# Graph attention layer with layer norm, edge-weighted mask, output projection and residual

A Trainium2 kernel in raw Bass, and a series of changes to it. Each change is traced through the code, then its result is given.

The kernel normalises three 128-row tiles of x, applies ReLU and transposes them through PSUM. Its projections use 56 weight slabs, streamed through a three-deep `raw` buffer and, for most of them, a four-deep ring of `w_hi`/`w_lo` pairs. Each fp32 operand is split into a high part, written mostly by ScalarE, and a low part, written by VectorE or GpSimd, and TensorE mostly sums three products per pair of operands. GpSimd scatters edge values into DRAM cells that become the attention mask; scores, softmax and head values then run by head pairs, and the output projection is added to x plus `bo` and stored in seven pieces. Every engine runs its own instruction stream, and counted semaphores such as `tile_hi`, `v2_lo`, `slab_used` and `out_done` are what order accesses to SBUF and to the eight PSUM banks.

## The inputs

The reference program's inputs, by name, type and shape:

~~~text
x: float32 [384, 1024]
src: int32 [6528]
dst: int32 [6528]
edge_type_5: int32 [6528]
L0_gnn_edge_type_weights: float32 [4]
L0_gnn_wq: float32 [1024, 1024]
L0_gnn_bq: float32 [1024]
L0_gnn_wk: float32 [1024, 1024]
L0_gnn_bk: float32 [1024]
L0_gnn_wv: float32 [1024, 1024]
L0_gnn_bv: float32 [1024]
L0_gnn_wiq: float32 [1024, 1024]
L0_gnn_biq: float32 [1024]
L0_gnn_wik: float32 [1024, 1024]
L0_gnn_bik: float32 [1024]
L0_gnn_wiv: float32 [1024, 1024]
L0_gnn_biv: float32 [1024]
L0_gnn_wo: float32 [1024, 1024]
L0_gnn_bo: float32 [1024]
~~~

## The kernel

This version passes the check below. Parts that the changes do not touch are left out, as marked.

~~~python
from contextlib import ExitStack
import numpy as np
import concourse.bass as bass
from concourse import mybir
F32 = mybir.dt.float32
F32R = mybir.dt.float32r
F16 = mybir.dt.float16
BF16 = mybir.dt.bfloat16
I32 = mybir.dt.int32
ALU = mybir.AluOpType
ACT = mybir.ActivationFunctionType
P = 128
N = 384
F = 1024
H = 16
D = F // H
NT = N // P
KT = F // P
PAIRS = H // 2
E = 6528
ET = E // P
EG = 4
GROUPS = -(-ET // EG)
DST_ROW = 64
NW = 3 + 3 + 1
SLABS = NW * KT
HALF = 512
GS = F // HALF
KS = KT // GS
RAW = 3
RING = 4
AHEAD = RING - 1
EPS = 1e-5
LOW = -3.0e38
SCALE = 1.0 / float(np.sqrt(D))
UNWRITTEN = -1.0
assert SCALE == 0.125 and H * D == F and ET * P == E
V0, VV0, Q0, QK0, O0 = 0, KT, 2 * KT, 4 * KT, 6 * KT
BQ, BK, BV, BIQ, BIK, BIV = (n * KT for n in range(6))
WARM = [18, 3, 0]
UNITS_FROM = 2
STEPS = 3 * KT
FIRST_STEPS = 20
ROW_BLOCKS = N // D
CHAIN = (NT + ET) // 2
LATE = CHAIN - NT
UNIT_ORDER = [6, 0, 7, 1, 8, 2, 9, 3, 10, 4, 11, 5, 12]
assert 2 * CHAIN == NT + ET and LATE == 6 * EG and sorted(UNIT_ORDER) == list(range(GROUPS))
LO_ALL = QK0 + 2 + AHEAD
SLABS_OF_STEP = [((37 + 2 * j,), (38 + 2 * j,)) for j in range(PAIRS - 1)]
LAST_SLABS = [51, 52, 53, 54, 55]
assert [s for step in SLABS_OF_STEP for part in step for s in part] + LAST_SLABS == list(range(LO_ALL, SLABS))
def tiles_of(group):
    return range(group * EG, min((group + 1) * EG, ET))
def gat_kernel(nc, slabs, x, edge_cols, edge_rows, edge_weights, biases, bo, out):
    with ExitStack() as ctx:
        def sb(name, shape, dt):
            return ctx.enter_context(nc.sbuf_tensor(name, shape, dt))
        def sem(name):
            return ctx.enter_context(nc.semaphore(name))
# ... lines 61 to 113 left out
        def prob_part(c):
            return prob_flat[:, c * NT * N:(c + 1) * NT * N].rearrange("p (t n) -> p t n", n=N)
# ... lines 116 to 122 left out
        cells = [nc.dram_tensor(f"cells{c}", (N * N + P, 1), F32) for c in range(2)]
        key_rows = nc.dram_tensor("key_rows", (1, E), F32)
        def key_copy(pos):
            (flat, first), n = [
                (prob_flat, 27), (prob_flat, 31), (spare, 0), (work, 0), (work, 4), (work, 8), (prob_flat, 19),
                (prob_flat, 23), (prob_flat, 3), (prob_flat, 7), (prob_flat, 11), (prob_flat, 15), (prob_flat, 0)
            ][pos], len(tiles_of(UNIT_ORDER[pos])) * P
            return flat[:, first * P:first * P + n]
        def cell_rows(c):
            return cells[c][0:N * N, :].rearrange("(t p n) a -> p t (n a)", p=P, n=N)
        banks = ctx.enter_context(nc.psum_tensor("banks", [P, 8, HALF], F32))
        bank = [banks[:, i, :] for i in range(8)]
        h_bank = bank[0:6] + bank[7:8]
        tile_bank = bank[6:8]
        v2_bank = [bank[3:6], bank[0:3]]
        cut = HALF + HALF // 2
        out_pieces = [(0, n, slice(0, HALF), bank[b][:, :]) for n, b in enumerate((4, 5, 2))]
        out_pieces += [(1, n, slice(HALF, F), bank[b][:, :]) for n, b in enumerate((3, 0))]
        out_pieces += [(1, 2, slice(HALF, cut), bank[1][:, 0:cut - HALF]), (1, 2, slice(cut, F), bank[6][:, 0:F - cut])]
        edges_in, rows_in, small_in, y_in = sem("edges_in"), sem("rows_in"), sem("small_in"), sem("y_in")
        ew_in = sem("ew_in")
        x_in = [[sem(f"x_in{t}_{b}") for b in range(2)] for t in range(NT)]
        slab_in = [sem(f"slab_in{r}") for r in range(RAW)]
        const_step, iota_ok, above_ok = sem("const_step"), sem("iota_ok"), sem("above_ok")
        dump_ok, ident_ok, fill_ok = sem("dump_ok"), sem("ident_ok"), sem("fill_ok")
        edge_step, rows_ok, key_row_ok, keys_out, later_ok, value_ok = (
# ... lines 149 to 152 left out
        scattered = [sem(f"scattered{c}") for c in range(2)]
        mask_in = sem("mask_in")
        sp_step, sp_in, sp_exp, sp_ln, sp_ok = sem("sp_step"), sem("sp_in"), sem("sp_exp"), sem("sp_ln"), sem("sp_ok")
        mask_step, mask_ok = sem("mask_step"), sem("mask_ok")
        stats_step, stats_agg, eps_ok, rstd_ok, shift_ok, h_ok = (
            sem("stats_step"), sem("stats_agg"), sem("eps_ok"), sem("rstd_ok"), sem("shift_ok"), sem("h_ok"))
        h_step, h_last_ok = sem("h_step"), sem("h_last_ok")
        h_turned, h_hi, h_lo = sem("h_turned"), sem("h_hi"), sem("h_lo")
        half_hi, half_lo, early_hi, second_lo = sem("half_hi"), sem("half_lo"), sem("early_hi"), sem("second_lo")
        second_hi = sem("second_hi")
        slab_hi, slab_lo, slab_lo_dve, slab_used = sem("slab_hi"), sem("slab_lo"), sem("slab_lo_dve"), sem("slab_used")
        tile_hi, tile_lo, bias_ok = sem("tile_hi"), sem("tile_lo"), sem("bias_ok")
        v2_done, v2_hi, v2_lo = sem("v2_done"), sem("v2_hi"), sem("v2_lo")
        score_done, masked = sem("score_done"), sem("masked")
        exp_done, inv_ok, prob_ok = sem("exp_done"), sem("inv_ok"), sem("prob_ok")
        pt_done, pt_done_high = sem("pt_done"), sem("pt_done_high")
        pt_hi_ok, pt_lo_ok = sem("pt_hi_ok"), sem("pt_lo_ok")
        head_done, half_ok, head_sum, head_hi, head_lo = (
            sem("head_done"), sem("half_ok"), sem("head_sum"), sem("head_hi"), sem("head_lo"))
        y_ok, out_done, out_ok, stored = sem("y_ok"), sem("out_done"), sem("out_ok"), sem("stored")
        halves_done = sem("halves_done")
        def h_turned_at(k, t):
            return h_bank[k][:, t * P:(t + 1) * P] if k < KT - 1 else bank[t][:, N:N + P]
        def h_all(k):
            return h_bank[k][:, 0:N] if k < KT - 1 else banks[:, 0:NT, N:N + P]
        def as_turned(a, k):
            return a[:, k, :] if k < KT - 1 else a[:, k, :].rearrange("p (t m) -> p t m", m=P)
        def score_place(n):
            return (0, 2, 0)[n]
        def head_bank(pair):
            return bank[6:8] if pair < PAIRS - 1 else bank[0:2]
        def turn_place(pair, m):
            return (6, 2, 0)[m] if pair < PAIRS - 2 else (2, 0, 2)[m]
        def in_blocks(a):
            return a.rearrange("p (b d) -> p b d", d=D)
        def prob_chunk(j, n, x):
            return prob[:, j % 2, n, :, x, :]
        def turned(pair, m):
            at = turn_place(pair, m)
            return banks[:, at:at + 2, 0:2 * NT * D].rearrange("p x (n d) -> p n x d", d=D)
        def as_turned_probs(pt, m):
            return pt[:, 2 * m:2 * m + 2, :].rearrange("p b (n x d) -> p (b n) x d", x=2, d=D)
        block = ctx.enter_context(nc.Block())
        def tile_place(t):
            if t < KT:
                return b_hi[:, t, :], b_lo[:, t, :], bias[:, BV + t:BV + t + 1], tile_bank[t % 2]
            if t < 3 * KT:
                j = t - KT
                hi, lo = (b_hi, b_lo) if j < KT else (c_hi, c_lo)
                return hi[:, j % KT, :], lo[:, j % KT, :], bias_qk[:, j // 2, j % 2:j % 2 + 1], tile_bank[t % 2]
            pair, x = (t - 3 * KT) // 2, t % 2
            hi, lo, b = [(q2_hi, q2_lo, BIQ), (k2_hi, k2_lo, BIK)][x]
            return hi[:, :], lo[:, :], bias[:, b + pair:b + pair + 1], bank[pair_place(pair) + x]
        def pair_place(pair):
            return 6 if pair == 1 else 4
        def slabs_done(t):
            return t + 1 if t < KT else t + KT + 1 if t < 3 * KT else QK0 + 2 * ((t - 3 * KT) // 2 + 1)
        def slab_loads(s):
            if Q0 <= s < QK0:
                return [(raw[:, s % RAW, :], slabs[Q0 + (s - Q0) // 2 + KT * (s % 2)])]
            if QK0 <= s < O0:
                first, half = s - s % 2, slice(s % 2 * D, (s % 2 + 1) * D)
                return [(raw[rows_of(x)[0], s % RAW, :], slabs[first + x, half, :]) for x in range(2)]
            return [(raw[:, s % RAW, :], slabs[s])]
        def loads_through(s):
            return sum(len(slab_loads(r)) for r in range(s % RAW, s + 1, RAW))
        def raw_place(s):
            if Q0 <= s < QK0:
                return raw[:, s % RAW, :].rearrange("p (k a d) -> p a k d", a=2, d=D)
            return raw[:, s % RAW, :]
# ... lines 223 to 233 left out
        def used_place(s):
            return (w_hi[:, s % RING, :], w_lo[:, s % RING, :]) if Q0 <= s < QK0 else split_place(s)
        def last_of(s):
            return s + 1 - s % 2 if Q0 <= s < QK0 else s
        def wait_split_place(eng, s):
            if s >= O0 + KS:
                eng.wait_ge(slab_used, O0)
            elif s >= RING:
                eng.wait_ge(slab_used, last_of(s) - RING + 1)
        def lo_by_vector(s):
            return 2 <= s < LO_ALL
        def lo_count(s):
            return sum(lo_by_vector(r) == lo_by_vector(s) for r in range(s + 1))
        def wait_lo(eng, s):
            eng.wait_ge(slab_lo_dve if lo_by_vector(s) else slab_lo, lo_count(s))
        def pairs_of(g):
            return slice(g * PAIRS // GS, (g + 1) * PAIRS // GS)
        def v2_from(g, t, half, x):
            part, _ = rows_of(half)
            return v2_bank[g][t][part, :].rearrange("p (a b d) -> p a b d", b=2, d=D)[:, :, x, :]
        def chunk_at(j, n, x):
            return 6 * j + 2 * n + x
        def turn_at(pair, m):
            return NT * pair + m
        def rows_of(h):
            own = (h % 2) * D
            return slice(own, own + D), slice(D - own, 2 * D - own)
        @block.sync
        def _(sp_eng):
            for t in range(NT):
                sp_eng.dma_start(x_sb[:, t, 0:HALF], x[t * P:(t + 1) * P, 0:HALF]).then_inc(x_in[t][0], 16)
            def load_keys(pos):
                unit = UNIT_ORDER[pos]
                part = key_rows[0:1, unit * EG * P:(unit * EG + len(tiles_of(unit))) * P]
                sp_eng.dma_start(key_copy(pos), part.to_broadcast([P, len(tiles_of(unit)) * P])).then_inc(
                    keys_in[pos], 16)
            for s in range(SLABS):
                if s >= RAW:
                    wait_lo(sp_eng, s - RAW)
                    if s == RAW:
                        sp_eng.wait_ge(half_lo, 1)
                if s == 0:
                    sp_eng.wait_ge(x_in[0][0], 16)
                for into, source in slab_loads(s):
                    sp_eng.dma_start(into, source).then_inc(slab_in[s % RAW], 16)
                if s == 1:
                    sp_eng.dma_start(ew[:], edge_weights.rearrange("(a n) -> a n", a=1).to_broadcast([P, 4])).then_inc(
                        ew_in, 16)
                    sp_eng.dma_start(bias[:], biases).then_inc(small_in, 16)
                    for i in range(2):
                        sp_eng.dma_start(rows_i[:, i, :], edge_rows[i * DST_ROW:i * DST_ROW + ET, :]).then_inc(rows_in, 16)
                    sp_eng.dma_start(cols_i[:], edge_cols).then_inc(edges_in, 16)
                if s == 2:
                    for c in range(2):
                        sp_eng.wait_ge(fill_ok, c + 1)
                        sp_eng.dma_start(cell_rows(c), prob_part(c)).then_inc(filled, 16)
                if s == 4:
                    sp_eng.wait_ge(key_row_ok, 1)
                    sp_eng.dma_start(key_rows[0, :].rearrange("(t e) -> t e", e=P), key_row).then_inc(keys_out, 16)
                if 6 <= s < 4 + GROUPS:
                    if s == 6:
                        sp_eng.wait_ge(keys_out, 16)
                    elif s == 10:
                        sp_eng.wait_ge(filled, 32)
                    if s < 8:
                        load_keys(2 * (s - 6))
                        load_keys(2 * (s - 6) + 1)
                    else:
                        load_keys(s - 4)
                if s == Q0 + 2:
                    sp_eng.wait_ge(h_turned, KT)
                    sp_eng.wait_ge(later_ok, 3 * EG)
                    for t in range(NT):
                        sp_eng.dma_start(y[:, t, :], x[t * P:(t + 1) * P, :]).then_inc(y_in, 16)
                    sp_eng.dma_start(bo_sb, bo.rearrange("(a n) -> a n", a=1).to_broadcast([P, F])).then_inc(y_in, 16)
            for i, (_, n, cols_out, _) in enumerate(out_pieces):
                sp_eng.wait_ge(out_ok, i + 1)
                sp_eng.dma_start(out[n * P:(n + 1) * P, cols_out], y[:, n, cols_out]).then_inc(stored, 16)
            sp_eng.wait_ge(stored, 16 * len(out_pieces))
        @block.gpsimd
        def _(pool):
# ... lines 315 to 329 left out
            for c in range(2):
                nc.gpsimd.memset(prob_part(c), (LOW, UNWRITTEN)[c]).then_inc(fill_ok, 1)
            for t in range(NT):
                pool.wait_ge(stats_step, 2 * t + 1)
                left_sum = stats[:, t, 0, 2:3]
                nc.gpsimd.tensor_scalar(left_sum, left_sum, EPS * F, 0.0, ALU.add, ALU.add).then_inc(eps_ok, 1)
                pool.wait_ge(stats_agg, t + 1)
                nc.gpsimd.tensor_tensor(rstd[:, t:t + 1], mean_var[:, t, 1:2], minus_half[:, 0:1],
                                        ALU.pow).then_inc(rstd_ok, 1)
            def split_lo(s):
                hi, lo = split_place(s)
                if s == 1:
                    pool.wait_ge(second_hi, 1)
                    nc.gpsimd.tensor_tensor(lo[:, 0:HALF], raw[:, s, 0:HALF], hi[:, 0:HALF].bitcast(F32),
                                            ALU.subtract).then_inc(second_lo, 1)
                    pool.wait_ge(slab_hi, 1)
                    nc.gpsimd.tensor_tensor(lo[:, HALF:F], raw[:, s, HALF:F], hi[:, HALF:F].bitcast(F32),
                                            ALU.subtract).then_inc(slab_lo, 1)
                    return
                pool.wait_ge(slab_hi, s)
                nc.gpsimd.tensor_tensor(lo, raw[:, s % RAW, :], hi.bitcast(F32), ALU.subtract).then_inc(slab_lo, 1)
            def pair_lo_part(pair):
                pool.wait_ge(head_hi, pair + 1)
                nc.gpsimd.tensor_tensor(a_lo[:, pair, :], head_out, a_hi[:, pair, :].bitcast(F32),
                                        ALU.subtract).then_inc(head_lo, 1)
            pool.wait_ge(early_hi, 1)
            nc.gpsimd.tensor_tensor(w_lo[:, 0, HALF:F], raw[:, 0, HALF:F], w_hi[:, 0, HALF:F].bitcast(F32),
                                    ALU.subtract).then_inc(slab_lo, 1)
            def scatter(i, c):
                if i == 0:
                    pool.wait_ge(filled, 32)
                    pool.wait_ge(sp_ok, 1)
                    pool.wait_ge(dump_ok, 1 + NT)
                else:
                    pool.wait_ge(scattered[c], 16 * i)
                if c == 0 and i < NT:
                    nc.gpsimd.indirect_dma_start(
# ... lines 367 to 369 left out
                t = i - NT if c == 0 else LATE + i
                pool.wait_ge(value_ok, 1)
                pool.wait_ge(cell_ok, UNIT_ORDER.index(t // EG) + 1)
                nc.gpsimd.indirect_dma_start(
                    out=cells[c][:, :], out_offset=bass.IndirectOffsetOnAxis(ap=cell[:, t:t + 1], axis=0),
                    in_=value[:, t:t + 1], in_offset=None).then_inc(scattered[c], 16)
            split_lo(1)
            pool.wait_ge(rows_in, 32)
            nc.gpsimd.tensor_copy(rows, rows_i).then_inc(rows_ok, 1)
            pool.wait_ge(rows_ok, 1)
            nc.gpsimd.tensor_scalar(key_row, rows[:, 0, :], float(N), 0.0, ALU.mult, ALU.add).then_inc(rows_ok, 1)
            pool.wait_ge(rows_ok, 2)
            nc.gpsimd.tensor_tensor(key_row, key_row, rows[:, 1, :], ALU.add).then_inc(key_row_ok, 1)
# ... lines 383 to 389 left out
            def norm_part(j, n):
                for x in range(2):
                    c = 2 * n + x
                    pool.wait_ge(inv_ok, 3 * j + n + 1)
                    nc.gpsimd.tensor_scalar(prob_chunk(j, n, x), prob_chunk(j, n, x),
                                            row_inv[:, j % 2, c:c + 1], 1.0, ALU.mult, ALU.mult).then_inc(prob_ok, 1)
# ... lines 396 to 413 left out
        def _(act):
            def split_hi(s):
                act.wait_ge(slab_in[s % RAW], 16 * loads_through(s))
                wait_split_place(act, s)
                nc.scalar.activation(split_place(s)[0], raw_place(s), ACT.Copy).then_inc(slab_hi, 1)
            def tile_hi_part(t):
                hi, _, b, psum = tile_place(t)
                act.wait_ge(slab_used, slabs_done(t))
                if t == KT:
                    act.wait_ge(bias_ok, 4)
                nc.scalar.activation(hi, psum[:, 0:N], ACT.Identity, bias=b).then_inc(tile_hi, 1)
            def bias_parts():
                for x, b in enumerate((BQ, BK)):
                    own, _ = rows_of(x)
                    for half in range(2):
                        part, _ = rows_of(half)
                        nc.scalar.activation(bias_qk[own, :, half], bias[part, b:b + KT], ACT.Copy).then_inc(bias_ok, 1)
            def v2_hi_part(g, ts):
                for t in ts:
                    if t < NT - 1:
                        act.wait_ge(v2_done, g * (NT - 1) + t + 1)
                    else:
                        act.wait_ge(slab_used, VV0 + (g + 1) * KS)
                    for half in range(2):
                        for x in range(2):
                            own, _ = rows_of(x)
                            nc.scalar.activation(v2[own, 2 * t + half, pairs_of(g), x, :], v2_from(g, t, half, x),
                                                 ACT.Copy).then_inc(v2_hi, 1)
            def first_slab_hi():
                half = slice(0, HALF)
                act.wait_ge(slab_in[0], 16)
                nc.scalar.activation(w_hi[:, 0, half], raw[:, 0, half], ACT.Copy).then_inc(half_hi, 1)
            def scale_last(part):
                nc.scalar.activation(x_sb[:, NT - 1, part], x_sb[:, NT - 1, part], ACT.Copy,
                                     scale=rstd[:, NT - 1:NT]).then_inc(h_ok, 1)
            for t in range(NT):
                act.dma_start(x_sb[:, t, HALF:F], x[t * P:(t + 1) * P, HALF:F]).then_inc(x_in[t][1], 16)
            for t in range(NT):
                if t == NT - 1:
                    first_slab_hi()
                if t < NT - 1:
                    act.wait_ge(shift_ok, t + 1)
                    nc.scalar.activation(x_sb[:, t, :], x_sb[:, t, :], ACT.Relu, scale=rstd[:, t:t + 1],
                                         bias=shift[:, t:t + 1]).then_inc(h_ok, 1)
                else:
                    act.wait_ge(h_step, 1)
                    act.wait_ge(rstd_ok, NT)
                    for part in (slice(0, P), slice(P, HALF)):
                        scale_last(part)
            for k in range(KT):
                if k == KT - 1:
                    act.wait_ge(h_lo, NT)
                act.wait_ge(h_turned, 1 if k == 0 else min(k + 1 + KT // 2, KT))
                nc.scalar.activation(as_turned(a_hi, k), h_all(k), ACT.Copy).then_inc(h_hi, 1)
                if k == KT - 3:
                    act.wait_ge(slab_in[1], 16)
                    nc.scalar.activation(w_hi[:, 1, 0:HALF], raw[:, 1, 0:HALF], ACT.Copy).then_inc(second_hi, 1)
            nc.scalar.activation(w_hi[:, 1, HALF:F], raw[:, 1, HALF:F], ACT.Copy).then_inc(slab_hi, 1)
            for s in range(2, AHEAD):
                split_hi(s)
            act.wait_ge(sp_in, 1)
            nc.scalar.activation(sp[:, 2, :], sp[:, 1, :], ACT.Exp).then_inc(sp_exp, 1)
            act.wait_ge(small_in, 16)
            for s in range(QK0 + 2):
                if s < 2:
# ... lines 479 to 482 left out
                if s < VV0:
                    if s >= 2:
                        tile_hi_part(s)
                    if s == 0:
                        act.wait_ge(sp_exp, 1)
                        nc.scalar.activation(sp[:, 3, :], sp[:, 2, :], ACT.Ln, bias=1.0).then_inc(sp_ln, 1)
                    if s == 2:
                        act.wait_ge(sp_ln, 1)
                        nc.scalar.activation(sp[:, 2, 0:3], minus_half[:], ACT.Exp).then_inc(sp_exp, 1)
                elif s < Q0:
                    if s == VV0:
                        bias_parts()
                    if s == VV0 + KS - 1:
                        v2_hi_part(0, range(NT))
                elif s < QK0:
                    if s == Q0:
                        v2_hi_part(1, range(2))
                    if s % 2 == 0:
                        tile_hi_part(s - KT)
                    if s == Q0 + 1:
                        v2_hi_part(1, [2])
                elif s == QK0 + 1:
                    for second_of in range(2):
                        tile_hi_part(3 * KT + second_of)
            def pair_hi_part(pair):
                act.wait_ge(head_sum, 2 * pair + 2)
                nc.scalar.activation(a_hi[:, pair, :], head_out, ACT.Copy).then_inc(head_hi, 1)
            def exp_part(j, n):
                for x in range(2):
                    c = 2 * n + x
                    act.wait_ge(masked, chunk_at(j, n, x) + 1)
                    nc.scalar.activation(prob_chunk(j, n, x), prob_chunk(j, n, x), ACT.Exp, scale=-1.0,
                                         bias=neg_max[:, j % 2, c:c + 1],
                                         accum_out=row_sum[:, j % 2, c:c + 1]).then_inc(exp_done, 1)
            def pt_hi_part(pair, m):
                both = pair * ROW_BLOCKS + 2 * m + 2
                act.wait_ge(pt_done, both)
                act.wait_ge(pt_done_high, both)
                if pair >= 1:
                    act.wait_ge(head_done, pair)
                nc.scalar.activation(as_turned_probs(pt_hi, m), turned(pair, m), ACT.Copy).then_inc(pt_hi_ok, 1)
            def half_part(pair):
                act.wait_ge(head_done, pair + 1)
                b = BIV + pair
                for x in range(2):
# ... lines 528 to 567 left out
        def _(dve):
# ... lines 569 to 579 left out
            def edge_sign():
                dve.wait_ge(ew_in, 16)
                nc.vector.tensor_scalar(sp[:, 0, :], ew[:], -1.0, None, ALU.mult).then_inc(sp_step, 1)
                nc.vector.tensor_scalar(sp[:, 4, :], ew[:], 0.0, None, ALU.max).then_inc(sp_step, 1)
                dve.wait_ge(sp_step, 1)
                nc.vector.tensor_tensor(sp[:, 1, :], sp[:, 0, :], ew[:], ALU.min).then_inc(sp_in, 1)
            def shift_part(t):
                dve.wait_ge(rstd_ok, t + 1)
                nc.vector.scalar_tensor_tensor(shift[:, t:t + 1], mean_var[:, t, 0:1], -1.0, rstd[:, t:t + 1],
                                               op0=ALU.mult, op1=ALU.mult).then_inc(shift_ok, 1)
# ... lines 590 to 600 left out
            def edge_unit_cells(pos):
# ... lines 602 to 606 left out
                dve.wait_ge(live_ok, pos + 1)
                nc.vector.tensor_tensor(cell[:, a:b], live[:, a:b], dump[:, a:b], ALU.add).then_inc(cell_ok, 1)
            def edge_unit(pos):
                edge_unit_later(pos)
                edge_unit_cells(pos)
            def edge_values():
                dve.wait_ge(sp_ln, 1)
                dve.wait_ge(sp_step, 2)
                nc.vector.tensor_tensor(sp[:, 0, :], sp[:, 3, :], sp[:, 4, :], ALU.add).then_inc(sp_step, 1)
                dve.wait_ge(sp_step, 3)
                nc.vector.tensor_scalar(sp[:, 1, :], sp[:, 0, :], 1.0 / SCALE, None, ALU.mult).then_inc(sp_ok, 1)
# ... lines 618 to 620 left out
                for c in range(1, 4):
# ... lines 622 to 625 left out
                    dve.wait_ge(value_step, 2 * c)
                    nc.vector.tensor_tensor(into[:, :], live[:], last, ALU.add).then_inc(
                        value_step if c < 3 else value_ok, 1)
                dve.wait_ge(value_ok, 1)
            for t in range(NT):
                for b in range(2):
                    dve.wait_ge(x_in[t][b], 16)
                    nc.vector.bn_stats(stats[:, t, b, :], x_sb[:, t, b * HALF:(b + 1) * HALF]).then_inc(stats_step, 1)
                    if t >= 1 and b == 0:
                        shift_part(t - 1)
                dve.wait_ge(stats_step, 2 * (t + 1))
                dve.wait_ge(eps_ok, t + 1)
                nc.vector.bn_aggr(mean_var[:, t, :], stats[:, t, :, :]).then_inc(stats_agg, 1)
            dve.wait_ge(stats_agg, NT)
            for b in range(2):
                h_last = x_sb[:, NT - 1, b * HALF:(b + 1) * HALF]
                nc.vector.tensor_scalar(h_last, h_last, mean_var[:, NT - 1, 0:1], 0.0, ALU.subtract,
                                        ALU.max).then_inc(h_step, 1)
            dve.wait_ge(rstd_ok, NT)
            dve.wait_ge(h_step, 2)
            nc.vector.tensor_scalar(h_last, h_last, rstd[:, NT - 1:NT], None, ALU.mult).then_inc(h_last_ok, 1)
            dve.wait_ge(half_hi, 1)
            nc.vector.tensor_tensor(w_lo[:, 0, 0:HALF], raw[:, 0, 0:HALF], w_hi[:, 0, 0:HALF].bitcast(F32),
                                    ALU.subtract).then_inc(half_lo, 1)
            dve.wait_ge(slab_in[0], 16)
            nc.vector.tensor_copy(w_hi[:, 0, HALF:F], raw[:, 0, HALF:F]).then_inc(early_hi, 1)
            def tile_lo_part(t):
                hi, lo, b, psum = tile_place(t)
                dve.wait_ge(tile_hi, t + 1)
                nc.vector.scalar_tensor_tensor(lo, psum[:, 0:N], b, hi.bitcast(F32),
                                               op0=ALU.add, op1=ALU.subtract).then_inc(tile_lo, 1)
            def v2_lo_part(g, ts):
                for t in ts:
                    dve.wait_ge(v2_hi, 4 * (g * NT + t + 1))
                    for half in range(2):
                        for x in range(2):
                            own, _ = rows_of(x)
                            nc.vector.tensor_tensor(v2[own, 2 * t + half, pairs_of(g), 1 - x, :], v2_from(g, t, half, x),
                                                    v2[own, 2 * t + half, pairs_of(g), x, :].bitcast(F32),
                                                    ALU.subtract).then_inc(v2_lo, 1)
            def pair_lo_part(pair):
                dve.wait_ge(head_hi, pair + 1)
                nc.vector.tensor_tensor(a_lo[:, pair, :], head_out, a_hi[:, pair, :].bitcast(F32),
                                        ALU.subtract).then_inc(head_lo, 1)
            def split_lo(s):
                dve.wait_ge(slab_hi, s)
                hi, lo = split_place(s)
                nc.vector.tensor_tensor(lo, raw_place(s), hi.bitcast(F32), ALU.subtract).then_inc(slab_lo_dve, 1)
            def build_mask():
                dve.wait_ge(mask_in, 32)
                nc.vector.scalar_tensor_tensor(mask_part, mask_late, 0.0, mask, op0=ALU.is_lt,
                                               op1=ALU.mult).then_inc(mask_step, 1)
                dve.wait_ge(mask_step, 1)
                nc.vector.scalar_tensor_tensor(mask, mask_late, 0.0, mask_part, op0=ALU.max,
                                               op1=ALU.add).then_inc(mask_ok, 1)
            for k in range(KT):
                dve.wait_ge(h_hi, k + 1)
                nc.vector.tensor_tensor(as_turned(a_lo, k), h_all(k), as_turned(a_hi, k).bitcast(F32),
                                        ALU.subtract).then_inc(h_lo, 1)
            edge_sign()
            for s in range(2, AHEAD):
                split_lo(s)
            for s in range(QK0 + 2):
# ... lines 689 to 702 left out
                elif s < Q0:
                    if s < UNITS_FROM + GROUPS:
                        edge_unit(s - UNITS_FROM)
                    if s == VV0 + KS - 1:
                        v2_lo_part(0, range(NT))
                elif s < QK0:
                    if s == Q0:
                        v2_lo_part(1, range(2))
                    if s % 2 == 0:
                        tile_lo_part(s - KT)
                    if s == Q0 + 1:
                        v2_lo_part(1, [2])
                elif s == QK0:
                    build_mask()
                else:
                    for second_of in range(2):
                        tile_lo_part(3 * KT + second_of)
            def max_part(j, n):
# ... lines 721 to 731 left out
            def inv_part(j, n):
                dve.wait_ge(exp_done, chunk_at(j, n, 1) + 1)
                nc.vector.reciprocal(row_inv[:, j % 2, 2 * n:2 * n + 2],
                                     row_sum[:, j % 2, 2 * n:2 * n + 2]).then_inc(inv_ok, 1)
            def pt_lo_part(pair, m):
                dve.wait_ge(pt_hi_ok, turn_at(pair, m) + 1)
                nc.vector.tensor_tensor(as_turned_probs(pt_lo, m), turned(pair, m),
                                        as_turned_probs(pt_hi, m).bitcast(F32), ALU.subtract).then_inc(pt_lo_ok, 1)
            def head_part(pair):
                for x in range(2):
# ... lines 742 to 747 left out
            def y_part(t):
                dve.wait_ge(y_in, 16 * (NT + 1))
                nc.vector.tensor_tensor(y[:, t, :], y[:, t, :], bo_sb, ALU.add).then_inc(y_ok, 1)
# ... lines 751 to 785 left out
            pair_lo_part(last - 1)
            head_part(last)
            pair_lo_part(last)
            dve.wait_ge(y_ok, NT)
            for i, (_, n, cols_out, psum) in enumerate(out_pieces):
                dve.wait_ge(out_done, i + 1)
                nc.vector.tensor_tensor(y[:, n, cols_out], psum, y[:, n, cols_out], ALU.add).then_inc(out_ok, 1)
        @block.tensor
        def _(pe):
            def products(psum, w, a, first, last):
                nc.tensor.matmul(psum, w[0], a[0], start=first, stop=False)
                nc.tensor.matmul(psum, w[1], a[0], start=False, stop=False)
                return nc.tensor.matmul(psum, w[0], a[1], start=False, stop=last)
            def split_slab(s):
                wait_lo(pe, last_of(s))
                return used_place(s)
            def tile(t, a_h, a_l, ks=range(KT)):
# ... lines 803 to 816 left out
                if k == KT - 1:
                    mm.then_inc(slab_used, 1)
            def moving(s, base, a_h, a_l, banks, done):
                hi, lo = split_slab(s)
# ... lines 821 to 831 left out
            def warm(n):
                for _ in range(n):
                    nc.tensor.matmul(tile_bank[0][:, 0:N], above[:], iota[:], start=True, stop=True)
            def turn_h(k, t):
                mm = nc.tensor.transpose(h_turned_at(k, t), x_sb[:, t, k * P:(k + 1) * P], ident[:])
                if t == NT - 1:
                    mm.then_inc(h_turned, 1)
# ... lines 839 to 848 left out
            turn_h(0, NT - 1)
            pe.wait_ge(h_last_ok, 1)
            for k in range(KT // 2, KT):
                turn_h(k, NT - 1)
# ... lines 853 to 855 left out
            def first_tile():
                hi, lo = split_place(0)
                psum = tile_place(0)[3]
                def low_part(k):
                    pe.wait_ge(h_lo, k + 1)
                    return nc.tensor.matmul(psum[:, 0:N], hi[:, k * P:(k + 1) * P], a_lo[:, k, :], start=False,
                                            stop=(k == KT - 1))
                pe.wait_ge(half_hi, 1)
                for k in range(KT):
                    c = slice(k * P, (k + 1) * P)
                    pe.wait_ge(h_hi, k + 1)
                    if k == KT // 2:
                        wait_lo(pe, 0)
                    nc.tensor.matmul(psum[:, 0:N], hi[:, c], a_hi[:, k, :], start=(k == 0), stop=False)
                    if k == 0:
                        pe.wait_ge(half_lo, 1)
                    nc.tensor.matmul(psum[:, 0:N], lo[:, c], a_hi[:, k, :], start=False, stop=False)
                    if k >= 2:
# ... lines 874 to 880 left out
            for s in range(VV0, Q0):
                if s - VV0 < KS:
                    pe.wait_ge(tile_lo, (s - VV0 + 1) * GS)
                moving(s, VV0, b_hi, b_lo, v2_bank, v2_done)
            for t in range(KT, 3 * KT):
                tile(t, a_hi, a_lo)
            def pair_steps(pair, first, end):
                if first == 0:
                    pe.wait_ge(v2_lo, 4 * GS * NT)
                    if pair >= 1:
                        pe.wait_ge(tile_lo, 3 * KT + (0, 0, 2, 6)[pair] if pair < 4 else 3 * KT + 2 * pair)
                for step in range(first, end):
                    half, k, p = step // STEPS, step % STEPS // 3, step % 3
# ... lines 894 to 903 left out
                                              a[own, block_at % KT, :], start=(step == 0), stop=(step == 2 * STEPS - 1))
                    if step % STEPS == STEPS - 1:
                        mm.then_inc(slab_used, 1)
            def scores(j, n):
                m, at = slice(n * P, (n + 1) * P), score_place(n)
                if n == 0:
                    pe.wait_ge(tile_lo, 3 * KT + 2 * (j + 1))
                if n == 2:
                    pe.wait_ge(masked, chunk_at(j, 0, 1) + 1)
                elif j >= 2:
                    pe.wait_ge(pt_lo_ok, turn_at(j - 2, (2, 1)[n]) + 1)
                elif j == 1:
                    pe.wait_ge(masked, chunk_at(0, (2, 1)[n], 1) + 1)
                for p, (q, k) in enumerate(((q2_hi, k2_hi), (q2_hi, k2_lo), (q2_lo, k2_hi))):
                    for x in range(2):
                        own, _ = rows_of(x)
                        mm = nc.tensor.matmul(bank[at + x][:, 0:N], q[own, m], k[own, :],
                                              start=(p == 0), stop=(p == 2))
                        if p == 2:
                            mm.then_inc(score_done, 1)
            def turn(pair, m):
                at, j = turn_place(pair, m), pair + 1
# ... lines 926 to 949 left out
            def pair_values(pair):
# ... lines 951 to 957 left out
                for i, (b, p) in enumerate(order):
                    pe.wait_ge((pt_hi_ok, pt_lo_ok)[p], turn_at(pair, b // 2) + 1)
                    for x in range(2):
                        own, _ = rows_of(x)
                        w = v2[own, b, pair, :, :].rearrange("p c d -> p (c d)")
                        mm = nc.tensor.matmul(head_bank(pair)[x][:, 0:N], w, (pt_hi, pt_lo)[p][own, b, :],
                                              start=(i == 0), stop=(i == len(order) - 1))
                mm.then_inc(head_done, 1)
            def out_part(piece, ks):
                g, n, cols_out, psum = out_pieces[piece]
                m = slice(n * P, (n + 1) * P)
                for k in ks:
                    s, b = O0 + g * KS + k // GS, k % GS
                    pe.wait_ge(head_lo, k + 1)
                    hi, lo = split_slab(s)
                    start = b * HALF - g * HALF
                    c = slice(cols_out.start + start, cols_out.stop + start)
                    mm = products(psum, (a_hi[:, k, m], a_lo[:, k, m]), (hi[:, c], lo[:, c]),
                                  k == 0, k == KT - 1)
                if k == KT - 1:
                    mm.then_inc(out_done, 1)
            def out_halves(visit, ks, swap):
                if visit >= 1:
                    pe.wait_ge(halves_done, 2 * visit)
                for k in ks:
                    hi, lo = split_slab(O0 + k // GS)
                    pe.wait_ge(head_lo, k + 1)
                    c = slice(k % GS * HALF, (k % GS + 1) * HALF)
                    for p, (a, w) in enumerate(((a_hi, hi), (a_hi, lo), (a_lo, hi))):
                        for x in range(2):
                            own, _ = rows_of(x)
                            piece = (x + swap) % 2
                            m = slice(piece * P, (piece + 1) * P)
                            mm = nc.tensor.matmul(out_pieces[piece][3], a[own, k, m], w[own, c],
                                                  start=(visit == 0 and k == 0 and p == 0), stop=False)
                            if k == ks[-1] and p == 2:
                                mm.then_inc(halves_done, 1)
            pair_steps(0, 0, 2 * STEPS)
            pair_steps(1, 0, FIRST_STEPS)
# ... lines 997 to 1035 left out
            out_part(2, range(0, 6))
            for n in range(3):
                out_part(n, [6])
            out_part(3, range(0, 7))
            for piece in range(4):
                out_part(piece, [KT - 1])
            for piece in range(4, 7):
                out_part(piece, range(0, KT))
def kernel(x, src, dst, edge_type_5, L0_gnn_edge_type_weights, L0_gnn_wq, L0_gnn_bq, L0_gnn_wk, L0_gnn_bk,
           L0_gnn_wv, L0_gnn_bv, L0_gnn_wiq, L0_gnn_biq, L0_gnn_wik, L0_gnn_bik, L0_gnn_wiv, L0_gnn_biv,
           L0_gnn_wo, L0_gnn_bo):
    import concourse.bacc as bacc
    from concourse.bass_utils import run_bass_kernel_spmd
    def stay(w):
        return np.asarray(w).reshape(KT, P, KT, P).transpose(0, 3, 2, 1).reshape(KT, P, F)
    def move(w):
        return np.asarray(w).reshape(GS, HALF, KS, GS, P).transpose(0, 2, 4, 3, 1).reshape(KT, P, F)
    second = np.stack([stay(L0_gnn_wiq), stay(L0_gnn_wik)], axis=1).reshape(2 * KT, P, F)
    slabs = np.concatenate([stay(L0_gnn_wv), move(L0_gnn_wiv), stay(L0_gnn_wq), stay(L0_gnn_wk), second,
                            move(L0_gnn_wo)])
    edges = [np.asarray(a).reshape(ET, P) for a in (src, dst, edge_type_5)]
    rows = np.zeros((P, P), edges[0].dtype)
    rows[0:ET], rows[DST_ROW:DST_ROW + ET] = edges[0], edges[1]
    biases = np.concatenate([np.asarray(b).reshape(KT, P) for b in (
        L0_gnn_bq, L0_gnn_bk, L0_gnn_bv, L0_gnn_biq, L0_gnn_bik, L0_gnn_biv)]).T
    arrays = {
        "in_slabs": slabs, "in_x": np.asarray(x), "in_edge_cols": np.stack(edges).transpose(2, 0, 1),
        "in_edge_rows": rows, "in_edge_weights": np.asarray(L0_gnn_edge_type_weights), "in_biases": biases,
        "in_bo": np.asarray(L0_gnn_bo),
    }
    arrays = {name: np.ascontiguousarray(a) for name, a in arrays.items()}
    nc = bacc.Bacc("TRN2", target_bir_lowering=False, num_devices=1)
    args = [nc.dram_tensor(name, a.shape, mybir.dt.from_np(a.dtype), kind="ExternalInput").ap()
            for name, a in arrays.items()]
    out = nc.dram_tensor("out_y", (N, F), F32, kind="ExternalOutput").ap()
    gat_kernel(nc, *args, out)
    return run_bass_kernel_spmd(nc, [arrays], core_ids=[0]).results[0]["out_y"]
~~~

## The check

Each version is built for the chip and then run in the instruction-level simulator with its race detector on. The run must end, and the outputs must be finite and agree with the reference within bounds. A version can fail by a data race (a PSUM bank conflict among them), a semaphore race, a deadlock, NaN or inf, wrong values, a read of memory that it has not written, or a refusal by the build. The simulator fills memory that was never written with NaN and refuses most reads of bytes that still belong to an earlier tile.

## Change 1, to the kernel above

This one passes the check and is taken as given; a later change starts from it.

~~~diff
--- before.py
+++ after.py
@@ -706,12 +706,10 @@
                     if s == VV0 + KS - 1:
                         v2_lo_part(0, range(NT))
                 elif s < QK0:
-                    if s == Q0:
-                        v2_lo_part(1, range(2))
                     if s % 2 == 0:
                         tile_lo_part(s - KT)
-                    if s == Q0 + 1:
-                        v2_lo_part(1, [2])
+                    if s < Q0 + NT:
+                        v2_lo_part(1, [s - Q0])
                 elif s == QK0:
                     build_mask()
                 else:
~~~

## Change 2, to the kernel above

~~~diff
--- before.py
+++ after.py
@@ -25,6 +25,8 @@
 NW = 3 + 3 + 1
 SLABS = NW * KT
 HALF = 512
+LAST_SPLIT = 5
+QUARTER = 256
 GS = F // HALF
 KS = KT // GS
 RAW = 3
@@ -139,6 +141,7 @@
         out_pieces = [(0, n, slice(0, HALF), bank[b][:, :]) for n, b in enumerate((4, 5, 2))]
         out_pieces += [(1, n, slice(HALF, F), bank[b][:, :]) for n, b in enumerate((3, 0))]
         out_pieces += [(1, 2, slice(HALF, cut), bank[1][:, 0:cut - HALF]), (1, 2, slice(cut, F), bank[6][:, 0:F - cut])]
+        out_rest = bank[1][:, cut - HALF:HALF]
         edges_in, rows_in, small_in, y_in = sem("edges_in"), sem("rows_in"), sem("small_in"), sem("y_in")
         ew_in = sem("ew_in")
         x_in = [[sem(f"x_in{t}_{b}") for b in range(2)] for t in range(NT)]
@@ -170,6 +173,7 @@
         head_done, half_ok, head_sum, head_hi, head_lo = (
             sem("head_done"), sem("half_ok"), sem("head_sum"), sem("head_hi"), sem("head_lo"))
         y_ok, out_done, out_ok, stored = sem("y_ok"), sem("out_done"), sem("out_ok"), sem("stored")
+        rest_ok = sem("rest_ok")
         halves_done = sem("halves_done")
         def h_turned_at(k, t):
             return h_bank[k][:, t * P:(t + 1) * P] if k < KT - 1 else bank[t][:, N:N + P]
@@ -255,13 +259,22 @@
             return 6 * j + 2 * n + x
         def turn_at(pair, m):
             return NT * pair + m
+        def x_loads(t, queue):
+            if t < NT - 1:
+                return [(queue, slice(queue * HALF, (queue + 1) * HALF))]
+            return [(b, slice(queue * HALF + b * QUARTER, queue * HALF + (b + 1) * QUARTER)) for b in range(2)]
+        def x_part(t, b):
+            if t < NT - 1:
+                return x_sb[:, t, b * HALF:(b + 1) * HALF]
+            return x_sb[:, t, :].rearrange("p (a b c) -> p a b c", a=2, b=2)[:, :, b, :]
         def rows_of(h):
             own = (h % 2) * D
             return slice(own, own + D), slice(D - own, 2 * D - own)
         @block.sync
         def _(sp_eng):
             for t in range(NT):
-                sp_eng.dma_start(x_sb[:, t, 0:HALF], x[t * P:(t + 1) * P, 0:HALF]).then_inc(x_in[t][0], 16)
+                for b, part in x_loads(t, 0):
+                    sp_eng.dma_start(x_sb[:, t, part], x[t * P:(t + 1) * P, part]).then_inc(x_in[t][b], 16)
             def load_keys(pos):
                 unit = UNIT_ORDER[pos]
                 part = key_rows[0:1, unit * EG * P:(unit * EG + len(tiles_of(unit))) * P]
@@ -447,7 +460,8 @@
                 nc.scalar.activation(x_sb[:, NT - 1, part], x_sb[:, NT - 1, part], ACT.Copy,
                                      scale=rstd[:, NT - 1:NT]).then_inc(h_ok, 1)
             for t in range(NT):
-                act.dma_start(x_sb[:, t, HALF:F], x[t * P:(t + 1) * P, HALF:F]).then_inc(x_in[t][1], 16)
+                for b, part in x_loads(t, 1):
+                    act.dma_start(x_sb[:, t, part], x[t * P:(t + 1) * P, part]).then_inc(x_in[t][b], 16)
             for t in range(NT):
                 if t == NT - 1:
                     first_slab_hi()
@@ -495,12 +509,10 @@
                     if s == VV0 + KS - 1:
                         v2_hi_part(0, range(NT))
                 elif s < QK0:
-                    if s == Q0:
-                        v2_hi_part(1, range(2))
                     if s % 2 == 0:
                         tile_hi_part(s - KT)
-                    if s == Q0 + 1:
-                        v2_hi_part(1, [2])
+                    if s < Q0 + NT:
+                        v2_hi_part(1, [s - Q0])
                 elif s == QK0 + 1:
                     for second_of in range(2):
                         tile_hi_part(3 * KT + second_of)
@@ -629,8 +641,8 @@
                 dve.wait_ge(value_ok, 1)
             for t in range(NT):
                 for b in range(2):
-                    dve.wait_ge(x_in[t][b], 16)
-                    nc.vector.bn_stats(stats[:, t, b, :], x_sb[:, t, b * HALF:(b + 1) * HALF]).then_inc(stats_step, 1)
+                    dve.wait_ge(x_in[t][b], 16 if t < NT - 1 else 32)
+                    nc.vector.bn_stats(stats[:, t, b, :], x_part(t, b)).then_inc(stats_step, 1)
                     if t >= 1 and b == 0:
                         shift_part(t - 1)
                 dve.wait_ge(stats_step, 2 * (t + 1))
@@ -789,7 +801,11 @@
             dve.wait_ge(y_ok, NT)
             for i, (_, n, cols_out, psum) in enumerate(out_pieces):
                 dve.wait_ge(out_done, i + 1)
+                if i == len(out_pieces) - 1:
+                    dve.wait_ge(rest_ok, 1)
                 nc.vector.tensor_tensor(y[:, n, cols_out], psum, y[:, n, cols_out], ALU.add).then_inc(out_ok, 1)
+                if i == len(out_pieces) - 2:
+                    nc.vector.tensor_tensor(y[:, n, cut:F], out_rest, y[:, n, cut:F], ALU.add).then_inc(rest_ok, 1)
         @block.tensor
         def _(pe):
             def products(psum, w, a, first, last):
@@ -976,6 +992,20 @@
                                   k == 0, k == KT - 1)
                 if k == KT - 1:
                     mm.then_inc(out_done, 1)
+            def out_last():
+                _, n, _, psum = out_pieces[-2]
+                m = slice(n * P, (n + 1) * P)
+                parts = [(k, bank[1][:, :], 0, F - HALF, k == 0, False) for k in range(LAST_SPLIT)]
+                parts += [(k, psum, 0, cut - HALF, False, k == KT - 1) for k in range(LAST_SPLIT, KT)]
+                parts += [(k, out_pieces[-1][3], cut - HALF, F - HALF, k == LAST_SPLIT, k == KT - 1)
+                          for k in range(LAST_SPLIT, KT)]
+                for k, into, first, end, begins, ends in parts:
+                    pe.wait_ge(head_lo, k + 1)
+                    hi, lo = split_slab(O0 + KS + k // GS)
+                    c = slice(k % GS * HALF + first, k % GS * HALF + end)
+                    mm = products(into, (a_hi[:, k, m], a_lo[:, k, m]), (hi[:, c], lo[:, c]), begins, ends)
+                    if ends:
+                        mm.then_inc(out_done, 1)
             def out_halves(visit, ks, swap):
                 if visit >= 1:
                     pe.wait_ge(halves_done, 2 * visit)
@@ -1039,8 +1069,8 @@
             out_part(3, range(0, 7))
             for piece in range(4):
                 out_part(piece, [KT - 1])
-            for piece in range(4, 7):
-                out_part(piece, range(0, KT))
+            out_part(4, range(0, KT))
+            out_last()
 def kernel(x, src, dst, edge_type_5, L0_gnn_edge_type_weights, L0_gnn_wq, L0_gnn_bq, L0_gnn_wk, L0_gnn_bk,
            L0_gnn_wv, L0_gnn_bv, L0_gnn_wiq, L0_gnn_biq, L0_gnn_wik, L0_gnn_bik, L0_gnn_wiv, L0_gnn_biv,
            L0_gnn_wo, L0_gnn_bo):
~~~

The change loads and measures the last x tile by quarters, spreads ScalarE's second-group `v2_hi_part` calls over three steps, and splits the last output block between `bank[1]` and `bank[6]` in `out_last`. Two things are to be checked: whether VectorE's `v2_hi` waits and ScalarE's new order let both engines advance, and whether `out_rest` and `bank[6]` together add each product exactly once.

VectorE asks for `v2_hi` 16 and 20 at step 16, then issues `tile_lo_part(8)`, and asks for 24 at step 17. ScalarE issues `tile_hi_part(8)` before reaching 16, reaches 20 at step 17, and issues `tile_hi_part(10)` before 24. Tile 8 needs `slab_used` 17; TensorE has by then passed `pe.wait_ge(tile_lo, (s - VV0 + 1) * GS)` up to 8, so both tile banks are free without `tile_lo` 9. Tile 10 reuses tile 8's bank, and VectorE's `tile_lo_part(8)` precedes its wait for 24. Both engines advance.

`out_last` sends k 0 to 4 over all 512 columns of `bank[1]`, then k 5 to 7 to its first 256 and to `bank[6]`. Starts occur at k 0 and at k 5, in different banks. `out_rest` holds five products, `bank[6]` three: eight in all. VectorE reads `bank[1]` after `out_done` 6, and `bank[6]` after 7 and `rest_ok` 1.

`x_part(2, b)` covers exactly the two quarters, one per queue, that raise `x_in[2][b]` to the awaited 32.

Verdict: it passes the check.

Result: the version passed the check.

## Change 3, on top of change 2

~~~diff
--- before.py
+++ after.py
@@ -174,6 +174,7 @@
             sem("head_done"), sem("half_ok"), sem("head_sum"), sem("head_hi"), sem("head_lo"))
         y_ok, out_done, out_ok, stored = sem("y_ok"), sem("out_done"), sem("out_ok"), sem("stored")
         rest_ok = sem("rest_ok")
+        early_q_hi, early_q_lo = sem("early_q_hi"), sem("early_q_lo")
         halves_done = sem("halves_done")
         def h_turned_at(k, t):
             return h_bank[k][:, t * P:(t + 1) * P] if k < KT - 1 else bank[t][:, N:N + P]
@@ -434,7 +435,11 @@
                 act.wait_ge(slab_used, slabs_done(t))
                 if t == KT:
                     act.wait_ge(bias_ok, 4)
-                nc.scalar.activation(hi, psum[:, 0:N], ACT.Identity, bias=b).then_inc(tile_hi, 1)
+                rest = slice(0, N)
+                if t >= 3 * KT and t % 2 == 0:
+                    rest = slice(P, N)
+                    nc.scalar.activation(hi[:, 0:P], psum[:, 0:P], ACT.Identity, bias=b).then_inc(early_q_hi, 1)
+                nc.scalar.activation(hi[:, rest], psum[:, rest], ACT.Identity, bias=b).then_inc(tile_hi, 1)
             def bias_parts():
                 for x, b in enumerate((BQ, BK)):
                     own, _ = rows_of(x)
@@ -663,8 +668,14 @@
             nc.vector.tensor_copy(w_hi[:, 0, HALF:F], raw[:, 0, HALF:F]).then_inc(early_hi, 1)
             def tile_lo_part(t):
                 hi, lo, b, psum = tile_place(t)
+                rest = slice(0, N)
+                if t >= 3 * KT and t % 2 == 0:
+                    rest = slice(P, N)
+                    dve.wait_ge(early_q_hi, (t - 3 * KT) // 2 + 1)
+                    nc.vector.scalar_tensor_tensor(lo[:, 0:P], psum[:, 0:P], b, hi[:, 0:P].bitcast(F32),
+                                                   op0=ALU.add, op1=ALU.subtract).then_inc(early_q_lo, 1)
                 dve.wait_ge(tile_hi, t + 1)
-                nc.vector.scalar_tensor_tensor(lo, psum[:, 0:N], b, hi.bitcast(F32),
+                nc.vector.scalar_tensor_tensor(lo[:, rest], psum[:, rest], b, hi[:, rest].bitcast(F32),
                                                op0=ALU.add, op1=ALU.subtract).then_inc(tile_lo, 1)
             def v2_lo_part(g, ts):
                 for t in ts:
@@ -718,12 +729,10 @@
                     if s == VV0 + KS - 1:
                         v2_lo_part(0, range(NT))
                 elif s < QK0:
-                    if s == Q0:
-                        v2_lo_part(1, range(2))
                     if s % 2 == 0:
                         tile_lo_part(s - KT)
-                    if s == Q0 + 1:
-                        v2_lo_part(1, [2])
+                    if s < Q0 + NT:
+                        v2_lo_part(1, [s - Q0])
                 elif s == QK0:
                     build_mask()
                 else:
@@ -923,6 +932,7 @@
             def scores(j, n):
                 m, at = slice(n * P, (n + 1) * P), score_place(n)
                 if n == 0:
+                    pe.wait_ge(early_q_lo, j + 1)
                     pe.wait_ge(tile_lo, 3 * KT + 2 * (j + 1))
                 if n == 2:
                     pe.wait_ge(masked, chunk_at(j, 0, 1) + 1)
~~~

The change handles the first `P` columns of each second-layer query tile separately, under `early_q_hi` and `early_q_lo`, and spreads VectorE's second-group `v2_lo_part` calls over three steps. Two things are to be checked: whether each reader of columns `0:P` of `q2_hi` and `q2_lo` waits for their writes, and whether VectorE's new order of `tile_hi` and `v2_hi` waits agrees with ScalarE's order.

For pair 0's query tile, t = 24, ScalarE writes `hi[:, 0:P]` under `early_q_hi`, then the columns `P:N` under `tile_hi`. VectorE's first subtraction waits for `early_q_hi` 1 and raises `early_q_lo`; `scores(0, 0)` waits for `early_q_lo` 1 and `tile_lo` 26. These readers do wait for their writes.

From step 16 the printed ScalarE calls raise `tile_hi` to 9, `v2_hi` to 16 and 20, `tile_hi` to 11 and `v2_hi` to 24. VectorE asks for them in that same order, so the two agree.

The PSUM source decides. `tile_place(24)` gives `bank[4]`, and 384 fp32 columns, 1,536 bytes, lie in that one 2,048-byte bank. Once `early_q_hi` reaches 1, VectorE reads `psum[:, 0:P]` while ScalarE's next activation reads `psum[:, P:N]`. VectorE's wait for `tile_hi` 25 comes only after its read. The Trainium skill's PSUM page counts two reads of one bank and quadrant by these engines as a collision, even at disjoint columns. Nothing orders this pair.

Verdict: it fails with a data race.

Result: the version failed with a data race.

~~~text
PsumBankConflict: PSUM bank conflict (core 0): DVE READ(banks) and the earlier Activation READ(banks) both use PSUM bank 4, partitions 0-31, and nothing orders them: the earlier instruction is Activation instruction #111 and engine DVE is only synchronized with Activation instructions through #110. Two engines may not access one 2048-byte PSUM bank within the same 32-partition quadrant at the same time, reads included and whether or not their bytes overlap (here partitions 0-127 on Activation and 0-127 on DVE): the bank is one single-ported RAM per partition and the hardware does not arbitrate. On trn2 the NEFF runs to completion and NRT reports TRAINIUM_NC_ERROR_TYPE_PSUM_COLLISION (NRT_EXEC_COMPLETED_WITH_ERR, code 1004), a colliding read can return corrupted data and a colliding Activation or DVE write is mostly dropped; measured for every pairing of a PE write, an Activation read or write and a DVE read or write in one block, clean across quadrants and across banks. Order the two with a semaphore wait, or put them on different banks. (neuron-cc's scheduler fences such pairs, in a pass concourse does not run; Tile serializes the accesses to each PSUM bank.)
[cut]
~~~

## Change 4, on top of change 1

~~~diff
--- before.py
+++ after.py
@@ -25,6 +25,8 @@
 NW = 3 + 3 + 1
 SLABS = NW * KT
 HALF = 512
+LAST_SPLIT = 5
+QUARTER = 256
 GS = F // HALF
 KS = KT // GS
 RAW = 3
@@ -139,6 +141,7 @@
         out_pieces = [(0, n, slice(0, HALF), bank[b][:, :]) for n, b in enumerate((4, 5, 2))]
         out_pieces += [(1, n, slice(HALF, F), bank[b][:, :]) for n, b in enumerate((3, 0))]
         out_pieces += [(1, 2, slice(HALF, cut), bank[1][:, 0:cut - HALF]), (1, 2, slice(cut, F), bank[6][:, 0:F - cut])]
+        out_rest = bank[1][:, cut - HALF:HALF]
         edges_in, rows_in, small_in, y_in = sem("edges_in"), sem("rows_in"), sem("small_in"), sem("y_in")
         ew_in = sem("ew_in")
         x_in = [[sem(f"x_in{t}_{b}") for b in range(2)] for t in range(NT)]
@@ -170,6 +173,8 @@
         head_done, half_ok, head_sum, head_hi, head_lo = (
             sem("head_done"), sem("half_ok"), sem("head_sum"), sem("head_hi"), sem("head_lo"))
         y_ok, out_done, out_ok, stored = sem("y_ok"), sem("out_done"), sem("out_ok"), sem("stored")
+        rest_ok = sem("rest_ok")
+        early_q_hi, early_q_lo = sem("early_q_hi"), sem("early_q_lo")
         halves_done = sem("halves_done")
         def h_turned_at(k, t):
             return h_bank[k][:, t * P:(t + 1) * P] if k < KT - 1 else bank[t][:, N:N + P]
@@ -255,13 +260,22 @@
             return 6 * j + 2 * n + x
         def turn_at(pair, m):
             return NT * pair + m
+        def x_loads(t, queue):
+            if t < NT - 1:
+                return [(queue, slice(queue * HALF, (queue + 1) * HALF))]
+            return [(b, slice(queue * HALF + b * QUARTER, queue * HALF + (b + 1) * QUARTER)) for b in range(2)]
+        def x_part(t, b):
+            if t < NT - 1:
+                return x_sb[:, t, b * HALF:(b + 1) * HALF]
+            return x_sb[:, t, :].rearrange("p (a b c) -> p a b c", a=2, b=2)[:, :, b, :]
         def rows_of(h):
             own = (h % 2) * D
             return slice(own, own + D), slice(D - own, 2 * D - own)
         @block.sync
         def _(sp_eng):
             for t in range(NT):
-                sp_eng.dma_start(x_sb[:, t, 0:HALF], x[t * P:(t + 1) * P, 0:HALF]).then_inc(x_in[t][0], 16)
+                for b, part in x_loads(t, 0):
+                    sp_eng.dma_start(x_sb[:, t, part], x[t * P:(t + 1) * P, part]).then_inc(x_in[t][b], 16)
             def load_keys(pos):
                 unit = UNIT_ORDER[pos]
                 part = key_rows[0:1, unit * EG * P:(unit * EG + len(tiles_of(unit))) * P]
@@ -421,7 +435,11 @@
                 act.wait_ge(slab_used, slabs_done(t))
                 if t == KT:
                     act.wait_ge(bias_ok, 4)
-                nc.scalar.activation(hi, psum[:, 0:N], ACT.Identity, bias=b).then_inc(tile_hi, 1)
+                rest = slice(0, N)
+                if t >= 3 * KT and t % 2 == 0:
+                    rest = slice(P, N)
+                    nc.scalar.activation(hi[:, 0:P], psum[:, 0:P], ACT.Identity, bias=b).then_inc(early_q_hi, 1)
+                nc.scalar.activation(hi[:, rest], psum[:, rest], ACT.Identity, bias=b).then_inc(tile_hi, 1)
             def bias_parts():
                 for x, b in enumerate((BQ, BK)):
                     own, _ = rows_of(x)
~~~

The change loads SP's half of the last x tile by quarters, splits ScalarE's hi write of second-layer query tiles in two, and adds names for a split output. Two things are to be checked: whether VectorE's waits on `x_in[NT - 1]` cover every DMA that fills the columns `bn_stats` reads, and whether `tile_hi` alone orders the write of `hi[:, 0:P]` before `tile_lo_part` reads it.

On SP, `x_loads(2, 0)` makes two DMAs: columns 0:256 raise `x_in[2][0]` by 16, and columns 256:512 raise `x_in[2][1]` by 16. ScalarE's queue still loads `HALF:F` whole under `x_in[2][1]`. VectorE's loop is unchanged: at t = 2, b = 0 it waits for `x_in[2][0]` 16, and `bn_stats` reads `x_sb[:, t, b * HALF:(b + 1) * HALF]`, columns 0:512. The wait covers 0:256 only. The DMA that fills 256:512 signals the other semaphore, which VectorE has not yet waited on for this tile, so the read can run ahead of that write.

The b = 1 read holds a second fault: it waits for 16 of a total of 32, which the SP quarter alone can supply. It is issued behind the b = 0 read, so the first is met first.

ScalarE raises `tile_hi` on the later of its two activations. The Trainium skill's PSUM page calls that queue strict FIFO with increments on completion, so `tile_hi` does cover `hi[:, 0:P]`. The unordered read of `x_sb` remains.

Verdict: it fails with a data race.

Result: the version failed with a data race.

~~~text
RaceCondition: Single-core race (core 0)
READ(x_sb) without proper synchronization with prior op WRITE(x_sb) that updates x_in2_1 to 32, but this READ only waited on x_in2_1 >= 0. The prior op is SDMA packets on HWDGE queue of SP (qSPDynamicHW) engines 0,1,2,3,4,5,6,7,8,9,10,11,12,13,14,15 (#3 on engine 0).
Prior Instruction I-55 :  SP DMACopy out=[dt.float32@x_sb_set+2304:[[3072, 128], [1, 256]]] in=[dt.float32@in_x_set+262400:[[1024, 128], [1, 256]]] queue=qSPDynamicHW mode=Copy oob_is_err=True cce_op=AluOpType.bypass single_packet=False ant_dge_precooked=True  update:S[x_in2_1]+=16
Current Instruction I-1316 : DVE BNStats wait:S[x_in2_0]>=16 out=[dt.float32@stats_set+24:[[36, 128], [1, 6]]] in=[dt.float32@x_sb_set+2048:[[3072, 128], [1, 512]]]  update:S[stats_step]++1
~~~

## Change 5, to the kernel above

~~~diff
--- before.py
+++ after.py
@@ -156,7 +156,7 @@
         mask_step, mask_ok = sem("mask_step"), sem("mask_ok")
         stats_step, stats_agg, eps_ok, rstd_ok, shift_ok, h_ok = (
             sem("stats_step"), sem("stats_agg"), sem("eps_ok"), sem("rstd_ok"), sem("shift_ok"), sem("h_ok"))
-        h_step, h_last_ok = sem("h_step"), sem("h_last_ok")
+        h_step, h_last_ok, h_first = sem("h_step"), sem("h_last_ok"), sem("h_first")
         h_turned, h_hi, h_lo = sem("h_turned"), sem("h_hi"), sem("h_lo")
         half_hi, half_lo, early_hi, second_lo = sem("half_hi"), sem("half_lo"), sem("early_hi"), sem("second_lo")
         second_hi = sem("second_hi")
@@ -352,6 +352,9 @@
                 pool.wait_ge(head_hi, pair + 1)
                 nc.gpsimd.tensor_tensor(a_lo[:, pair, :], head_out, a_hi[:, pair, :].bitcast(F32),
                                         ALU.subtract).then_inc(head_lo, 1)
+            pool.wait_ge(half_hi, 1)
+            nc.gpsimd.tensor_tensor(w_lo[:, 0, 0:HALF], raw[:, 0, 0:HALF], w_hi[:, 0, 0:HALF].bitcast(F32),
+                                    ALU.subtract).then_inc(half_lo, 1)
             pool.wait_ge(early_hi, 1)
             nc.gpsimd.tensor_tensor(w_lo[:, 0, HALF:F], raw[:, 0, HALF:F], w_hi[:, 0, HALF:F].bitcast(F32),
                                     ALU.subtract).then_inc(slab_lo, 1)
@@ -460,10 +463,10 @@
                     act.wait_ge(rstd_ok, NT)
                     for part in (slice(0, P), slice(P, HALF)):
                         scale_last(part)
-            for k in range(KT):
+            for k in range(1, KT):
                 if k == KT - 1:
                     act.wait_ge(h_lo, NT)
-                act.wait_ge(h_turned, 1 if k == 0 else min(k + 1 + KT // 2, KT))
+                act.wait_ge(h_turned, min(k + 1 + KT // 2, KT))
                 nc.scalar.activation(as_turned(a_hi, k), h_all(k), ACT.Copy).then_inc(h_hi, 1)
                 if k == KT - 3:
                     act.wait_ge(slab_in[1], 16)
@@ -644,9 +647,8 @@
             dve.wait_ge(rstd_ok, NT)
             dve.wait_ge(h_step, 2)
             nc.vector.tensor_scalar(h_last, h_last, rstd[:, NT - 1:NT], None, ALU.mult).then_inc(h_last_ok, 1)
-            dve.wait_ge(half_hi, 1)
-            nc.vector.tensor_tensor(w_lo[:, 0, 0:HALF], raw[:, 0, 0:HALF], w_hi[:, 0, 0:HALF].bitcast(F32),
-                                    ALU.subtract).then_inc(half_lo, 1)
+            dve.wait_ge(h_turned, 1)
+            nc.vector.tensor_copy(as_turned(a_hi, 0), h_all(0)).then_inc(h_first, 1)
             dve.wait_ge(slab_in[0], 16)
             nc.vector.tensor_copy(w_hi[:, 0, HALF:F], raw[:, 0, HALF:F]).then_inc(early_hi, 1)
             def tile_lo_part(t):
@@ -863,7 +865,10 @@
                 pe.wait_ge(half_hi, 1)
                 for k in range(KT):
                     c = slice(k * P, (k + 1) * P)
-                    pe.wait_ge(h_hi, k + 1)
+                    if k == 0:
+                        pe.wait_ge(h_first, 1)
+                    else:
+                        pe.wait_ge(h_hi, k)
                     if k == KT // 2:
                         wait_lo(pe, 0)
                     nc.tensor.matmul(psum[:, 0:N], hi[:, c], a_hi[:, k, :], start=(k == 0), stop=False)
~~~

The change moves the first half-slab's `w_lo` subtraction to GpSimd and the copy into `a_hi[:, 0, :]` to VectorE under `h_first`, leaving ScalarE's loop to start at 1. Two things are to be checked: whether every wait on `h_hi` asks for a count that the remaining increments reach, and whether each read of `a_hi[:, 0, :]` is ordered after the write that increments `h_first`.

ScalarE's loop runs k from 1 to 7, so `h_hi` ends at 7. In `first_tile` TensorE asks for `h_first` at k = 0 and then for `h_hi` k, at most 7, which is reached. VectorE's loop keeps `dve.wait_ge(h_hi, k + 1)`, so its k = 7 asks for 8 and would stall for ever.

The read at k = 0 comes seven iterations sooner. VectorE writes `a_hi[:, 0, :]` with the copy that raises `h_first`, copies `w_hi[:, 0, HALF:F]`, waits for `h_hi` 1 and subtracts `as_turned(a_hi, k)`. That `h_hi` now comes from ScalarE's k = 1, which waited for `h_turned` 6; through TensorE this reaches back on VectorE to `h_last_ok`, the instruction before the copy. VectorE's loop does not wait on `h_first`.

The Trainium skill's VectorE page says that DRAIN makes no same-engine read-after-write safe. It also measured one intervening operation as enough, so on a chip the `w_hi` copy may protect this read; the detector's rule is broken first.

Verdict: it fails with a data race.

Result: the version failed with a data race.

~~~text
RaceCondition: Single-core race (core 0)
READ(a_hi) without proper synchronization with prior op WRITE(a_hi) which is DVE instruction #15, but this READ is only synchronized with DVE instructions through #14.
Prior Instruction I-1322 : DVE TensorCopy wait:S[h_turned]>=1 out=[dt.float32r@a_hi_set:[[3072, 128], [1, 384]]] in=[dt.float32@banks_set:[[4096, 128], [1, 384]]]  update:S[h_first]++1
Current Instruction I-1326 : DVE TensorTensor wait:S[h_hi]>=1 out=[dt.float32r@a_lo_set:[[3072, 128], [1, 384]]] in=[dt.float32@banks_set:[[4096, 128], [1, 384]], dt.float32@a_hi_set:[[3072, 128], [1, 384]]] op=AluOpType.subtract  update:S[h_lo]++1
~~~

## Change 6, to the kernel above

~~~diff
--- before.py
+++ after.py
@@ -352,6 +352,9 @@
                 pool.wait_ge(head_hi, pair + 1)
                 nc.gpsimd.tensor_tensor(a_lo[:, pair, :], head_out, a_hi[:, pair, :].bitcast(F32),
                                         ALU.subtract).then_inc(head_lo, 1)
+            pool.wait_ge(half_hi, 1)
+            nc.gpsimd.tensor_tensor(w_lo[:, 0, 0:HALF], raw[:, 0, 0:HALF], w_hi[:, 0, 0:HALF].bitcast(F32),
+                                    ALU.subtract).then_inc(half_lo, 1)
             pool.wait_ge(early_hi, 1)
             nc.gpsimd.tensor_tensor(w_lo[:, 0, HALF:F], raw[:, 0, HALF:F], w_hi[:, 0, HALF:F].bitcast(F32),
                                     ALU.subtract).then_inc(slab_lo, 1)
@@ -460,10 +463,10 @@
                     act.wait_ge(rstd_ok, NT)
                     for part in (slice(0, P), slice(P, HALF)):
                         scale_last(part)
-            for k in range(KT):
+            for k in range(1, KT):
                 if k == KT - 1:
                     act.wait_ge(h_lo, NT)
-                act.wait_ge(h_turned, 1 if k == 0 else min(k + 1 + KT // 2, KT))
+                act.wait_ge(h_turned, min(k + 1 + KT // 2, KT))
                 nc.scalar.activation(as_turned(a_hi, k), h_all(k), ACT.Copy).then_inc(h_hi, 1)
                 if k == KT - 3:
                     act.wait_ge(slab_in[1], 16)
~~~

The change adds a GpSimd subtraction into `w_lo[:, 0, 0:HALF]` that increments `half_lo`, and starts ScalarE's `a_hi` loop at 1. Two things are to be checked: whether all writes of `w_lo[:, 0, 0:HALF]` are ordered among themselves and before its readers, and whether `a_hi[:, 0, :]` is written before it is read and every `h_hi` wait is reached.

VectorE still computes `w_lo[:, 0, 0:HALF]` behind `dve.wait_ge(half_hi, 1)`. GpSimd now writes the same bytes behind `pool.wait_ge(half_hi, 1)`. ScalarE raises `half_hi` once and releases both. GpSimd's earlier `pool.wait_ge(stats_agg, t + 1)` reaches VectorE's third `bn_aggr`; after that VectorE issues two `h_step` operations, the `h_last_ok` scale and only then its `w_lo` write. No wait orders the two writes. `half_lo` now totals 2 while its readers ask for 1, so one write alone can release them. Both writers subtract the same operands, so a chip would hold the intended values whichever lands last; the detector's rule is what breaks.

ScalarE's loop from 1 leaves `a_hi[:, 0, :]` without its copy and `h_hi` at 7, while VectorE reads slice 0 after `h_hi` 1 and asks for 8 at k = 7. This second fault comes later: `h_hi` 1 needs TensorE's transposes and comes behind ScalarE's scaling, queued after `half_hi`, whereas the last wait before each `w_lo` write is for `half_hi`. The conflicting writes are met first.

Verdict: it fails with a data race.

Result: the version failed with a data race.

~~~text
RaceCondition: Single-core race (core 0)
WRITE(w_lo) without proper synchronization with prior op WRITE(w_lo) which is DVE instruction #15, but this WRITE is only synchronized with DVE instructions through #11.
Prior Instruction I-1322 : DVE TensorTensor wait:S[half_hi]>=1 out=[dt.float32r@w_lo_set:[[4096, 128], [1, 512]]] in=[dt.float32@raw_set:[[3072, 128], [1, 512]], dt.float32@w_hi_set:[[4096, 128], [1, 512]]] op=AluOpType.subtract  update:S[half_lo]++1
Current Instruction I-259 :  PL TensorTensor wait:S[half_hi]>=1 out=[dt.float32r@w_lo_set:[[4096, 128], [1, 512]]] in=[dt.float32@raw_set:[[3072, 128], [1, 512]], dt.float32@w_hi_set:[[4096, 128], [1, 512]]] op=AluOpType.subtract  update:S[half_lo]++1
~~~
